# A change to a kernel

A Trainium2 kernel in raw Bass. Each change is traced through the code before it is run; then its result is given, and at the end why.

## The inputs

From the reference program:

~~~python
kernel_name = 'mk_decoder_postln_d1_seqx_r4_81aeb2'
~~~

The reference program's inputs, by name, type and shape:

~~~text
x: float32 [8, 112, 256]
ctx_1024: float32 [8, 375, 256]
mask_1x1xSxS2_ik0: int32 [1, 1, 112, 375]
L0_attn_w_qkv: float32 [256, 3072]
L0_attn_w_out: float32 [1024, 256]
L0_attn_b_out: float32 [256]
L0_xattn_Wq: float32 [256, 256]
L0_xattn_bq: float32 [256]
L0_xattn_Wk: float32 [256, 256]
L0_xattn_bk: float32 [256]
L0_xattn_Wv: float32 [256, 256]
L0_xattn_bv: float32 [256]
L0_xattn_Wo: float32 [256, 256]
L0_xattn_bo: float32 [256]
L0_ffn_up: float32 [8, 512, 256]
L0_ffn_gate: float32 [8, 512, 256]
L0_ffn_down: float32 [8, 256, 512]
L0_ffn_router: float32 [8, 256]
L0_ffn_w_up_s: float32 [512, 256]
L0_ffn_w_gate_s: float32 [512, 256]
L0_ffn_w_down_s: float32 [256, 512]
~~~

## The kernel

This version passes the check below. Parts that the changes do not touch are left out, as marked.

~~~python
from contextlib import ExitStack
import concourse.bass as bass
from concourse import mybir
dt = mybir.dt
F32, F32R, BF16, I32, U32 = dt.float32, dt.float32r, dt.bfloat16, dt.int32, dt.uint32
ALU = mybir.AluOpType
ACT = mybir.ActivationFunctionType
AX = mybir.AxisListType
B, S, C = 8, 112, 256
KC = C // 128
H = 16
D1 = 64
INNER = H * D1
# ... lines 14 to 20 stand in the diff
HT = HID // 128
T = B * S
TILE = 128
ROUTED_TILES = (T - E) // TILE + E
EPS = 1e-5
MASKED = 1e30
STRIPS = 4
GROUPS = H // STRIPS
SLOTS = B * GROUPS
RING = 2 * STRIPS
FEWEST_TILES = -(-T // TILE)
EXTRA_TILES = ROUTED_TILES - FEWEST_TILES
PAIRS = B // 2
NT = T // TILE
# ... lines 35 to 41 stand in the diff
        def sb(name, shape, d=F32):
            return ctx.enter_context(nc.sbuf_tensor(name, shape, d))
        def sem(name):
            return ctx.enter_context(nc.semaphore(name))
        def sems(name, n):
            return [sem(f"{name}_{j}") for j in range(n)]
        banks = ctx.enter_context(nc.psum_tensor("banks", [128, 8 * 512], F32))
        bank = [banks[:, j * 512:(j + 1) * 512] for j in range(8)]
        slots_x = nc.dram_tensor("slots_x", (ROUTED_TILES * TILE, C), F32, kind="Internal").ap()
        slots_s = nc.dram_tensor("slots_s", (ROUTED_TILES * TILE, C + 1), F32, kind="Internal").ap()
        ident = sb("ident", [128, 128])
        minus_half = sb("minus_half", [128, 1])
        xres = sb("xres", [128, NT, C])
        x2T = sb("x2T", [128, KC, T])
        wx = sb("wx", [128, 4, KC, C])
        cols = sb("cols", [128, 2, KC])
        rows = sb("rows", [128, 3, C])
# ... lines 59 to 67 left out
        blank = sb("blank", [128, C + 1])
# ... lines 69 to 80 left out
        v1 = [carve(INNER).rearrange("p (j n) -> p j n", j=QB) for _ in range(2)]
        qT = [carve(8 * S_PAIR).rearrange("p (k n) -> p k n", k=8) for _ in range(2)]
        kT = [carve(8 * S_PAIR).rearrange("p (k n) -> p k n", k=8) for _ in range(2)]
# ... lines 84 to 87 left out
        nm1 = sb("nm1", [128, H])
        rs1 = sb("rs1", [128, H])
        rc1 = sb("rc1", [128, H])
        mid = sb("mid", [128, 1, 2 * KC * S2])
        ctxT = mid[:, 0, :].rearrange("p (b k n) -> p b k n", b=2, k=KC)
# ... lines 93 to 104 stand in the diff
        oT2 = sb("oT2", [128, 4, S])
        o2 = sb("o2", [S, C])
        rc2 = rc1[0:S, :]
        on2T = x1T
        mask_i = sb("mask_i", [S, S2], I32)
        mask0 = sb("mask0", [S, S2])
# ... lines 111 to 114 left out
        p1_all = p2_all[:, 0:4 * QB * 128].rearrange("p (g i n) -> p g i n", g=4, i=QB)
        p1 = [p1_all[:, g] for g in range(4)]
        pT1 = [pT_all[:, g * QB * 128:(g + 1) * QB * 128].rearrange("p (j n) -> p j n", j=QB) for g in range(4)]
        SH = 4 * TILE
# ... lines 119 to 157 left out
        pause = sem("pause")
        consts = sem("consts")
        w_loaded = {n: sem(f"w_{n}") for n in ("out", "x", "small", "mask", "shared")}
        w_qk, w_v = sems("w_qk", 8), sems("w_v", 2)
        w_first, w_experts = sem("w_first"), sem("w_experts")
        xT_loaded = sems("xT_loaded", 2)
        zeroed = sem("zeroed")
        qk_pe, qk_sb, v1_pe, v1_sb = sem("qk_pe"), sem("qk_sb"), sem("v1_pe"), sem("v1_sb")
        scores1 = sems("scores1", 4)
        max1, norm1, turned1, padded1 = sem("max1"), sem("norm1"), sem("turned1"), sem("padded1")
        exp1 = sems("exp1", 4)
        rcp1 = sem("rcp1")
        pv1 = sems("pv1", 2)
        ot1 = sems("ot1", 2)
        wout1 = sem("wout1")
        xb1 = sem("xb1")
        y1, st1, ag1, ve1, rstd1, x1_done = (sem(n) for n in ("y1", "st1", "ag1", "ve1", "rstd1", "x1_done"))
        ctx_loaded = sems("ctx_loaded", 2)
# ... lines 176 to 181 stand in the diff
        scores2, max2, exp2, turn2 = sem("scores2"), sem("max2"), sem("exp2"), sem("turn2")
        pt2_act, pt2_dve = sem("pt2_act"), sem("pt2_dve")
        pv2 = sem("pv2")
        ot2 = sem("ot2")
        on_pe, rc_done, on_sb, ont_pe, ont_sb = (sem(n) for n in ("on_pe", "rc_done", "on_sb", "ont_pe", "ont_sb"))
        wo_pe = sem("wo_pe")
        y2, st2, ag2, ve2, rstd2, x2_done = (sem(n) for n in ("y2", "st2", "ag2", "ve2", "rstd2", "x2_done"))
        x2t_pe, x2t_sb = sem("x2t_pe"), sem("x2t_sb")
        lgt_sb = sem("lgt_sb")
        s_logit, s_route, s_incl, s_eload = sem("s_logit"), sem("s_route"), sem("s_incl"), sem("s_eload")
        sh_gu, sh_g, sh_h, sh_y, sh_ysb = (sem(n) for n in ("sh_gu", "sh_g", "sh_h", "sh_y", "sh_ysb"))
        scattered, tokens, shared_out = sem("scattered"), sem("tokens"), sem("shared_out")
        xs_loaded, shared_in = sem("xs_loaded"), sem("shared_in")
        xst_pe, xst_sb, gu_pe, g_sb, h_sb, ht_pe, ht_sb, yr_pe = (
            sem(n) for n in ("xst_pe", "xst_sb", "gu_pe", "g_sb", "h_sb", "ht_pe", "ht_sb", "yr_pe"))
        sum3, ids_sb, stats3, aggr3, ve3s, rstd3, done3, stored = (
            sem(n) for n in ("sum3", "ids_sb", "stats3", "aggr3", "ve3s", "rstd3", "done3", "stored"))
        PE_S1, PE_J1, PE_U1, PE_W1 = bank[0:2], bank[2:4], bank[4:8], bank[7][:, 256:512]
        U1_ALL = banks[:, 4 * 512:8 * 512].rearrange("p (c n) -> p c n", c=STRIPS)
        PE_S2, PE_V2, PE_M2 = bank[0:STRIPS], bank[5], bank[6]
        PE_T2 = (bank[4], bank[7], PE_S2[0], PE_S2[1])
        PE_L2 = PE_S2[2]
# ... lines 204 to 213 left out
        def _(sp):
# ... lines 215 to 223 left out
            for j, n in enumerate(("b_out", "bv", "bo")):
                sp.dma_start(rows[:, j, :], a[n].to_broadcast([128, C])).then_inc(w_loaded["small"], 16)
# ... lines 226 to 229 left out
            for j, n in enumerate(("wq", "wk", "wv", "wo")):
                sp.dma_start(wx[:, j], a[n]).then_inc(w_loaded["small"], 16)
            for p in range(2):
                sp.dma_start(ctxT[:, p], a["ctxT"][p]).then_inc(ctx_loaded[p], 16)
            sp.dma_start(ugs[:], a["ug"][E]).then_inc(w_loaded["shared"], 16)
            sp.dma_start(dns[:], a["dn"][E]).then_inc(w_loaded["shared"], 16)
            sp.wait_ge(consts, 3)
            for t in range(ROUTED_TILES):
                sp.dma_start(slots_x[t * TILE:(t + 1) * TILE, :], blank[:, 0:C]).then_inc(zeroed, 16)
            for t in range(ROUTED_TILES):
                sp.dma_start(slots_s[t * TILE:(t + 1) * TILE, :], blank[:]).then_inc(zeroed, 16)
            def load_ctx(b):
                sp.wait_ge(v_pe, (b - 2) * KT + KT)
                sp.dma_start(ctxT[:, b % 2], a["ctxT"][b]).then_inc(ctx_loaded[b % 2], 16)
            load_ctx(2)
            sp.wait_ge(wout1, NT)
# ... lines 246 to 250 left out
            def load_tile(t):
                sp.dma_start(xs, slots_x[bass.ds(t * TILE, TILE), :]).then_inc(xs_loaded, 16)
            def load_shared(t):
                sp.dma_start(shared_r, slots_s[bass.ds(t * TILE, TILE), :]).then_inc(shared_in, 16)
# ... lines 255 to 275 left out
        def _(g):
            g.memset(ident[:], 0.0).then_inc(consts, 1)
            g.memset(minus_half[:], -0.5).then_inc(consts, 1)
            g.memset(blank[:, 0:C], 0.0)
            g.iota(blank[:, C:C + 1], pattern=[[0, 1]], base=1 << 20, channel_multiplier=1,
                   allow_small_or_imprecise_dtypes=True).then_inc(consts, 1)
            g.wait_ge(consts, 3)
            g.affine_select(out=ident[:], in_=ident[:], compare_op=ALU.not_equal, fill=1.0, base=0,
                            pattern=[[-1, 128]], channel_multiplier=1).then_inc(consts, 1)
            g.wait_ge(consts, 4)
# ... lines 286 to 291 stand in the diff
            g.iota(steps7[:], pattern=[[TILE, 7]], base=0, channel_multiplier=0,
                   allow_small_or_imprecise_dtypes=True).then_inc(consts, 1)
# ... lines 294 to 299 left out
            def root(p, done):
                g.tensor_tensor(rstd[:, p:p + 1], veps[:, p:p + 1], minus_half[:], ALU.pow).then_inc(done, 1)
            for t in range(NT):
                if t >= 2:
                    g.wait_ge(y1, t - 1)
                g.tensor_tensor(xb[:, t % 2], xres[:, t], rows[:, 0], ALU.add).then_inc(xb1, 1)
                if t >= 1:
                    g.wait_ge(ve1, t)
                    root((t - 1) % 2, rstd1)
            g.wait_ge(ve1, NT)
            root((NT - 1) % 2, rstd1)
            def add_bo(t):
                g.wait_ge(x1_done, t + 1)
                if t < 2:
                    g.wait_ge(y1, NT)
                else:
                    g.wait_ge(y2, t - 1)
                g.tensor_tensor(xb[:, t % 2], xres[:, t], rows[:, 2], ALU.add).then_inc(xb2, 1)
            add_bo(0)
            add_bo(1)
            for t in range(NT):
                g.wait_ge(ve2, t + 1)
# ... lines 322 to 332 left out
            g.wait_ge(pv2, SLOTS)
# ... lines 334 to 355 left out
        def _(pe):
            def project_qk(n):
# ... lines 358 to 369 left out
                J = PE_J1[n % 2]
# ... lines 371 to 398 left out
            def score1(pair, b):
                pe.wait_ge(qk_sb, 8 * (b // 2) + (8 if pair else 6))
                for g in range(2):
                    if pair:
                        pe.wait_ge(exp1[g], b + 1)
                    elif b >= 1:
                        pe.wait_ge(exp1[g + 2], b)
                cols_b = slice((b % 2) * S, (b % 2 + 1) * S)
                for i in range(QB):
                    m = block1(i, b % 2 == 0)
                    at = (b % 2) * S + i * SQ
                    for strip in range(STRIPS):
                        for par in range(2):
                            r = slice(64 * par, 64 * par + 64)
                            mm = pe.matmul(PE_S1[par][SQ * strip:SQ * strip + m, i * 128:i * 128 + S],
                                           qT[b // 2 % 2][r, 4 * pair + strip, at:at + m],
                                           kT[b // 2 % 2][r, 4 * pair + strip, cols_b], start=True, stop=True)
                            if (i, strip) == (QB - 1, STRIPS - 1):
                                mm.then_inc(scores1[2 * pair + par], 1)
            def value1(pair, b):
                pe.wait_ge(turned1, b * 4 + (2 * pair + 2))
                if pair == 0:
                    pe.wait_ge(v1_sb, 2 * b + 2)
                if b >= 1:
                    pe.wait_ge(ot1[0], b)
                    pe.wait_ge(ot1[1], b)
                if b >= 2:
                    pe.wait_ge(y1, b - 1)
                for j in range(QB):
                    n = block1(j, False)
                    for par in range(2):
                        at = (2 * pair + par) * D1
                        for strip in range(STRIPS):
                            rows_s = slice(SQ * strip, SQ * strip + n)
                            mm = pe.matmul(PE_U1[strip][64 * par:64 * par + 64, pair * S:(pair + 1) * S],
                                           v1[b % 2][rows_s, j, at:at + D1], pT1[2 * pair + par][rows_s, j, 0:S],
                                           start=(j == 0), stop=(j == QB - 1))
                mm.then_inc(pv1[pair], 1)
            def out1(t):
# ... lines 438 to 441 left out
                else:
                    pe.wait_ge(y1, t)
                for k in range(8):
                    mm = pe.matmul(PE_W1[:, 0:C], oT1[:, k, t * TILE:(t + 1) * TILE], wout[:, k, :], start=(k == 0), stop=(k == 7))
                mm.then_inc(wout1, 1)
            def turn_x1(t, M=PE_M2):
                pe.wait_ge(x1_done, t + 1)
                for k in range(KC):
                    mm = pe.transpose(M[:, k * TILE:(k + 1) * TILE], xres[:, t, k * 128:(k + 1) * 128], ident[:])
                mm.then_inc(x1t_pe, 1)
            def project_q(i, M=PE_M2):
                pe.wait_ge(x1t_sb, 5 if i == 1 else min(-(-(i + 1) * S_PAIR // TILE), NT))
                for m in range(KC):
                    for k in range(KC):
                        mm = pe.matmul(M[:, m * S_PAIR:(m + 1) * S_PAIR], wx[:, 0, k, m * 128:(m + 1) * 128],
                                       x1T[:, k, i * S_PAIR:(i + 1) * S_PAIR], start=(k == 0), stop=(k == KC - 1))
                mm.then_inc(q_pe, 1)
            def project_k(m, b, M=PE_M2):
                if m == 0:
                    pe.wait_ge(ctx_loaded[b % 2], (b // 2 + 1) * 16)
                for k in range(KC):
                    mm = pe.matmul(M[:, 0:S2], wx[:, 1, k, m * 128:(m + 1) * 128], ctxT[:, b % 2, k, :],
# ... lines 464 to 471 stand in the diff
                J = PE_J1[c % 2]
                if b < B - 1 and c < 2:
                    project_v1(b + 1, c)
                elif b < B - 2:
                    project_qk(8 + 4 * b + c - 2)
                elif b == B - 2:
                    if c == 2:
                        pe.wait_ge(w_loaded["small"], 16 * 10)
                    if c < 4:
                        pe.wait_ge(v1_sb, 2 * B - 3 + c)
                        project_k(c - 2, 0, J)
                    else:
                        pe.wait_ge(k_sb, c - 3)
                        project_v(c - 4, 0, J)
                elif c < 2:
                    pe.wait_ge(v_sb, c + 1)
                    turn_x1(c, J)
                elif c == 2:
                    pe.wait_ge(x1t_sb, 1)
                    project_v(2, 0, J)
                elif c == 3:
                    project_q(0, J)
                elif c == 4:
                    pe.wait_ge(v_sb, KT)
                    project_k(0, 1, J)
                else:
# ... lines 498 to 505 stand in the diff
                project_v1(0, c)
# ... lines 507 to 525 stand in the diff
                    pe.matmul(PE_J1[0][:, 0:S], anyw, ident[0:S, 0:S], start=True, stop=True).then_inc(q_any, 1)
            def score2(n):
                b, g = n // GROUPS, n % GROUPS
# ... lines 529 to 533 left out
                else:
                    pe.wait_ge(max2, n * STRIPS)
# ... lines 536 to 539 left out
                for r in range(STRIPS):
                    rows_r = slice(32 * r, 32 * r + 32)
                    mm = pe.matmul(PE_S2[r][0:S, 0:S2], qz[rows_r, b // 2 % 2, m, par, b % 2, :], kT2[rows_r, b % 2, m, :],
                                   start=True, stop=True)
                mm.then_inc(scores2, 1)
            def turn2_(n, r):
                pe.wait_ge(exp2, n * STRIPS + r + 1)
# ... lines 547 to 549 left out
                elif n == 0 and r == 1:
                    pe.wait_ge(y1, NT)
                elif r == 0:
                    pe.wait_ge(pt2_act, n * 3 - 2)
                elif r == 1:
                    pe.wait_ge(pt2_act, n * 3 - 1)
                elif n + 1 < SLOTS:
# ... lines 557 to 563 stand in the diff
                pe.wait_ge(pt2_act, n * 3 + 3)
                pe.wait_ge(pt2_dve, n + 1)
                if g == 0:
                    pe.wait_ge(v_sb, b * KT + KT)
                    if b == 0:
                        pe.wait_ge(ot1[0], B)
# ... lines 570 to 578 stand in the diff
                for n in range(4):
                    mm = pe.transpose(M[0:S, n * 128:(n + 1) * 128], oT2[:, n, :], ident[:])
                mm.then_inc(on_pe, 1)
            def turn_on(b, M=PE_M2):
                pe.wait_ge(on_sb, b + 1)
                for k in range(KC):
                    mm = pe.transpose(M[:, k * S:(k + 1) * S], o2[:, k * 128:(k + 1) * 128], ident[0:S, 0:S])
                mm.then_inc(ont_pe, 1)
            def out2(t):
                pe.wait_ge(ont_sb, t + 2)
                for k in range(KC):
                    mm = pe.matmul(PE_M2[:, 0:C], on2T[:, k, t * TILE:(t + 1) * TILE], wx[:, 3, k, :], start=(k == 0), stop=(k == KC - 1))
                mm.then_inc(wo_pe, 1)
            def turn_x2(t, M=PE_L2):
                pe.wait_ge(x2_done, t + 1)
                for k in range(KC):
                    mm = pe.transpose(M[:, k * TILE:(k + 1) * TILE], xres[:, t, k * 128:(k + 1) * 128], ident[:])
                mm.then_inc(x2t_pe, 1)
            def between_first(g, place):
# ... lines 598 to 604 left out
                if (g, place) == (1, 2):
                    pe.wait_ge(x1t_sb, 4)
                    turn_x1(4)
                if (g, place) == (2, 0):
                    project_q(1)
                if (g, place) == (2, 2):
                    pe.wait_ge(q_sb, 2)
                    turn_x1(5)
                if (g, place) == (3, 0):
                    pe.wait_ge(x1t_sb, 6)
                    turn_x1(6)
            def between(n, place):
                b, g = n // GROUPS, n % GROUPS
                if place == 1:
                    pe.wait_ge(max2, n * STRIPS + 3)
                if b == 0:
# ... lines 621 to 627 stand in the diff
                        pe.wait_ge(ont_sb, 1)
                    else:
                        pe.wait_ge(y2, b - 2)
                    project_k(0, b + 1)
                if (g, place) == (1, 0) and 1 <= b < B - 1:
                    pe.wait_ge(k_sb, (b + 1) * KC + 1)
                    project_k(1, b + 1)
                if (g, place) == (1, 1) and b >= 3:
                    turn_x2(b - 3)
                if (g, place) == (1, 2) and b in (2, 4):
                    pe.wait_ge(k_sb, (b + 2) * KC)
                    project_q(b // 2 + 1)
                if (g, place) == (2, 0) and b >= 1:
# ... lines 641 to 644 left out
                    else:
                        pe.wait_ge(y2, B - 3)
                    turn_o(b - 1)
                if (g, place) == (2, 1) and b + 1 < B:
                    project_v(0, b + 1, PE_L2)
                if (g, place) == (3, 0) and b >= 1:
# ... lines 651 to 657 stand in the diff
                if n >= 2:
                    pe.wait_ge(pt2_act, (n - 1) * 3)
                    pe.wait_ge(pt2_dve, n - 1)
                if g == 1 and b >= 1:
                    pe.wait_ge(v_sb, b * KT + KT)
                if g == 2 and b >= 3:
                    pe.wait_ge(x2t_sb, b - 2)
                if g == 3 and b + 1 < B:
                    pe.wait_ge(v_sb, (b + 1) * KT + 1)
                if g == 0 and b >= 1:
                    pe.wait_ge(v_sb, b * KT + 2)
            for n in range(SLOTS):
# ... lines 670 to 675 left out
                    turn2_(n - 1, 2)
                    turn2_(n - 1, 3)
                between(n, 1)
# ... lines 679 to 690 stand in the diff
                    for j in range(STRIPS):
                        n = len(range(j, NT - 1, STRIPS))
                        tokens = x2T[:, k, :].rearrange("p (t n) -> p t n", n=TILE)[:, j:NT - 1:STRIPS, :]
                        mm = pe.matmul(bank[0][32 * j:32 * j + 32, 0:n * TILE].rearrange("p (t n) -> p t n", n=TILE), routerT[:, k, :], tokens,
                                       start=(k == 0), stop=(k == KC - 1))
                mm.then_inc(s_logit, 1)
            def logits_rest():
                pe.wait_ge(x2t_sb, NT)
                j = (NT - 1) % STRIPS
                for k in range(KC):
                    mm = pe.matmul(bank[7][32 * j:32 * j + 32, 0:TILE], routerT[:, k, :], x2T[:, k, (NT - 1) * TILE:T],
                                   start=(k == 0), stop=(k == KC - 1))
                mm.then_inc(s_logit, 1)
            def turn_logits(half):
                pe.wait_ge(lgt_sb, half + 1)
                n = 32 * min(STRIPS, NT - half * STRIPS)
# ... lines 707 to 709 left out
            def shared(n, part, ks=range(KC)):
                if part == 0 and n >= 2 and ks[0] == 0:
                    pe.wait_ge(sh_h, n - 1)
                grp, m = n // HT, n % HT
                for k in ks:
                    mm = pe.matmul(bank[2 + 2 * (n % 2) + part][:, 0:width(grp)], ugs[:, k, part * HID + m * 128:part * HID + (m + 1) * 128],
                                   x2T[:, k, grp * SH:grp * SH + width(grp)], start=(k == 0), stop=(k == KC - 1))
                if k == KC - 1:
                    mm.then_inc(sh_gu, 1)
            def shared_down(grp):
                pe.wait_ge(sh_h, (grp + 1) * HT)
                for n in range(width(grp) // TILE):
                    t = grp * 4 + n
                    if t >= 2:
                        pe.wait_ge(sh_ysb, t - 1)
                    for m in range(HT):
                        mm = pe.matmul(bank[6 + t % 2][:, 0:C], hTs[:, m, n * TILE:(n + 1) * TILE], dns[:, m, :],
# ... lines 727 to 741 stand in the diff
            turn_x2(NT - 1, bank[1])
            shared(1, 1, range(0, 1))
            logits_rest()
            shared(1, 1, range(1, 2))
            turn_logits(1)
            shared(2, 0)
            shared(2, 1, range(0, 1))
            pe.wait_ge(s_route, ROUTE_ONEHOT)
            pe.matmul(bank[1][:, 0:NT * E], upto, onehot.rearrange("p b e -> p (b e)"), start=True, stop=True)
            pe.matmul(bank[1][:, NT * E:2 * NT * E], ones[:], onehot.rearrange("p b e -> p (b e)"),
                      start=True, stop=True).then_inc(s_incl, 1)
            shared(2, 1, range(1, 2))
            for n in (3, 4):
                shared(n, 0)
                shared(n, 1)
# ... lines 757 to 813 left out
            def step(t, first, last):
# ... lines 815 to 821 left out
                down(t, d, first)
# ... lines 823 to 830 left out
        def _(act):
            def evac_v(c, b):
                act.wait_ge(v1_pe, 2 * b + c + 1)
                if b >= 2:
# ... lines 835 to 840 stand in the diff
                for i in range(QB):
                    n = QB * g + i
# ... lines 843 to 850 left out
            def evac_k(m, b, J=PE_M2):
                act.wait_ge(k_pe, b * KC + (m + 1))
                act.activation(kT2[:, b % 2, m, :], J[:, 0:S2], ACT.Identity, bias=cols[:, 1, m:m + 1]).then_inc(k_sb, 1)
            def evac_x1(t, M=PE_M2):
                act.wait_ge(x1t_pe, t + 1)
                act.activation(x1T[:, :, t * TILE:(t + 1) * TILE], M[:, 0:KC * TILE].rearrange("p (k n) -> p k n", k=KC),
                               ACT.Copy).then_inc(x1t_sb, 1)
            def evac_on(b):
                act.wait_ge(ont_pe, b + 1)
                act.activation(on2T[:, :, b * S:(b + 1) * S], PE_M2[:, 0:KC * S].rearrange("p (k n) -> p k n", k=KC),
                               ACT.Copy).then_inc(ont_sb, 1)
            def evac_x2(t, M=PE_L2):
                act.wait_ge(x2t_pe, t + 1)
                act.activation(x2T[:, :, t * TILE:(t + 1) * TILE], M[:, 0:KC * TILE].rearrange("p (k n) -> p k n", k=KC),
                               ACT.Copy).then_inc(x2t_sb, 1)
            act.dma_start(xT[:, 0], a["xT"][:, 0]).then_inc(xT_loaded[0], 16)
            for c in range(2):
                evac_v(c, 0)
# ... lines 869 to 891 stand in the diff
                act.wait_ge(max2, i + 1)
                act.activation(p2[i % RING], p2[i % RING], ACT.Exp, bias=nm2[:, i % H:i % H + 1], scale=-1.0).then_inc(exp2, 1)
            def evac_pt(n, r):
                i = n * STRIPS + r
# ... lines 896 to 902 stand in the diff
                if b == 0 and g >= 2:
                    evac_x1(g + 2)
                if g == 1 and 1 <= b < B - 1:
                    evac_k(0, b + 1)
            def between(n, place):
                b, g = n // GROUPS, n % GROUPS
                if (g, place) == (0, 1) and b == 0:
                    evac_x1(2)
                if (g, place) == (1, 0) and b == 0:
                    evac_x1(3)
                if (g, place) == (1, 0) and 1 <= b < B - 1:
# ... lines 914 to 921 stand in the diff
                before_exps(n)
                if n >= 1:
# ... lines 924 to 931 left out
                exps2(n, 2)
                between(n, 1)
# ... lines 934 to 941 stand in the diff
                n = 32 * ((NT - 1) % STRIPS)
                act.activation(lgT[0:n, TILE:2 * TILE], bank[0][0:n, TILE:2 * TILE], ACT.Copy).then_inc(lgt_sb, 1)
            def shared_silu(n):
                act.wait_ge(sh_gu, 2 * n + 1)
# ... lines 946 to 954 stand in the diff
            def tile_silu(t, first):
                act.wait_ge(gu_pe, t * 2 + 1)
                if not first:
                    act.wait_ge(h_sb, t)
                act.activation(gr[:], bank[2][:], ACT.Silu).then_inc(g_sb, 1)
            def evac_h(t, first):
                act.wait_ge(ht_pe, t + 1)
                if not first:
                    act.wait_ge(yr_pe, t)
                act.activation(hrT, bank[1][:].rearrange("p (k n) -> p k n", k=HT), ACT.Copy).then_inc(ht_sb, 1)
# ... lines 965 to 973 left out
        def _(v):
# ... lines 975 to 982 left out
            def rowmax(g, b):
                v.wait_ge(scores1[g], b + 1)
                if b >= 1:
                    v.wait_ge(exp1[g], b)
                v.tensor_reduce(nm1[:, QB * g:QB * g + QB], PE_S1[g % 2].rearrange("p (i n) -> p i n", i=QB)[:, :, 0:S],
                                AX.X, ALU.max, negate=True).then_inc(max1, 1)
            def normalise(g, b):
                c = slice(QB * g, QB * g + QB)
                v.wait_ge(exp1[g], b + 1)
                v.reciprocal(rc1[:, c], rs1[:, c]).then_inc(rcp1, 1)
                v.wait_ge(rcp1, b * 4 + (g + 1))
                v.tensor_tensor(p1[g][:, :, 0:S], p1[g][:, :, 0:S], rc1[:, c].unsqueeze(2).to_broadcast([128, QB, S]), ALU.mult).then_inc(norm1, 1)
            def turn_blocks(g, b):
                v.wait_ge(norm1, b * 4 + (g + 1))
                if b >= 1:
                    v.wait_ge(pv1[g // 2], b)
                elif g == 0:
# ... lines 1000 to 1009 stand in the diff
                v.sem_inc(pause, 1)
                v.bn_aggr(mv[:, p], stats[:, p]).then_inc(sa, 1)
# ... lines 1012 to 1018 stand in the diff
                v.tensor_scalar(xres[:, t], ybuf[:, p], mv[:, p, 0:1], rstd[:, p:p + 1], ALU.subtract, ALU.mult).then_inc(x1_done, 1)
            def mask_bias():
# ... lines 1021 to 1025 left out
                v.tensor_scalar(anym[:], allm[:], -1.0, 1.0, ALU.mult, ALU.add).then_inc(prep, 1)
# ... lines 1027 to 1030 left out
            def query_scale():
                v.wait_ge(q_any, 1)
                v.wait_ge(consts, 4)
                v.tensor_reduce(parity[:], ident[:].rearrange("p (a two d) -> p two a d", two=2, d=D2), AX.XY, ALU.add).then_inc(prep, 1)
                v.wait_ge(prep, 6)
                for par in range(2):
                    last = v.tensor_scalar(qscale[:, par].rearrange("p (j n) -> p j n", j=2),
                                           PE_J1[0][:, 0:S].unsqueeze(1).to_broadcast([128, 2, S]),
                                           parity[:, par:par + 1], -D2 ** -0.5, ALU.mult, ALU.mult)
                last.then_inc(prep, 1)
            def evac_q(i, M=PE_M2):
# ... lines 1042 to 1046 left out
                for m in range(KC):
                    last = v.scalar_tensor_tensor(out=qz[:, i % 2, m].rearrange("p a j n -> p a (j n)"),
                                                  in0=M[:, m * S_PAIR:(m + 1) * S_PAIR].unsqueeze(1).to_broadcast([128, 2, S_PAIR]),
# ... lines 1050 to 1058 stand in the diff
                if b < B - 2:
                    evac_qk(8 + 4 * b + c)
                elif b == B - 2 and c >= 2:
                    if c == 2:
                        v.wait_ge(v2_ones, 2)
                    evac_v(c - 2, 0, PE_J1[c - 2])
                elif b == B - 1 and c == 0:
                    evac_v(2, 0, PE_J1[0])
                elif b == B - 1 and c == 1:
                    evac_q(0, PE_J1[1])
            for b in range(B):
                rowmax(0, b)
                rowmax(1, b)
                normalise(0, b)
# ... lines 1073 to 1090 stand in the diff
                    mask_bias()
                if b == 1:
                    query_scale()
            def mask_and_max(n, r):
                i = n * STRIPS + r
                v.wait_ge(scores2, n + 1)
                if i >= RING:
                    v.wait_ge(turn2, i - RING + 1)
                v.sem_inc(pause, 1)
                v.tensor_tensor_reduce(p2[i % RING], PE_S2[r][0:S, 0:S2], bias[:], 1.0, 3e38, ALU.add, ALU.min,
                                       accum_out=nm2[:, i % H:i % H + 1]).then_inc(max2, 1)
            def evac_pt2(n):
                i = n * STRIPS + STRIPS - 1
# ... lines 1104 to 1110 stand in the diff
                    v.wait_ge(on_pe, b)
                v.tensor_copy(oT2[:], PE_V2[:, 0:4 * S].rearrange("p (k n) -> p k n", k=4)).then_inc(ot2, 1)
            def normalise2(b, M=PE_M2):
                o = M[0:S, :].rearrange("p (h d) -> p h d", h=H)
                v.wait_ge(on_pe, b + 1)
                v.reciprocal(rc2[:].unsqueeze(2), o[:, :, D2:D2 + 1]).then_inc(rc_done, 1)
# ... lines 1117 to 1124 stand in the diff
                v.tensor_scalar(xres[:, t], ybuf[:, p], mv[:, p, 0:1], rstd[:, p:p + 1], ALU.subtract, ALU.mult).then_inc(x2_done, 1)
            def between(n, place):
                b, g = n // GROUPS, n % GROUPS
                if n == 0 and place == 3:
                    ln1_a(NT - 1)
# ... lines 1130 to 1138 stand in the diff
                    evac_q(b // 2 + 1)
                if (g, place) == (2, 2) and b == 0:
                    evac_q(1)
                if (g, place) == (2, 0) and b >= 1:
                    evac_ot(b - 1)
                if (g, place) == (2, 4) and b >= 1:
                    normalise2(b - 1)
                if (g, place) == (2, 3) and b + 1 < B:
                    evac_v(0, b + 1, PE_L2)
                if (g, place) == (3, 3) and b + 1 < B:
                    evac_v(1, b + 1, PE_L2)
            for n in range(SLOTS):
# ... lines 1151 to 1155 left out
                between(n, 2)
                mask_and_max(n, 3)
                if n >= 1:
# ... lines 1159 to 1169 stand in the diff
                v.wait_ge(sh_g, k + 1)
                v.wait_ge(sh_gu, 2 * k + 2)
                v.tensor_tensor(hTs[:, k % HT, 0:width(k // HT)], gs[:, 0:width(k // HT)], bank[3 + 2 * (k % 2)][:, 0:width(k // HT)], ALU.mult).then_inc(sh_h, 1)
# ... lines 1173 to 1179 left out
            rest = slice(32 * ((NT - 1) % STRIPS), 32 * ((NT - 1) % STRIPS) + 32)
            v.tensor_copy(lgT[rest, TILE:2 * TILE], bank[7][rest, 0:TILE]).then_inc(lgt_sb, 1)
            v.wait_ge(s_logit, 3)
            chain(v.tensor_copy(logit, bank[6][:, 0:NT * 32].rearrange("p (b e) -> p b e", b=NT)[:, :, 0:E]))
# ... lines 1184 to 1204 left out
            for e in range(E):
                if e == 0:
                    v.tensor_copy(ends[:, 1:2], ntile[:, 0:1]).then_inc(s_eload, 1)
                else:
                    v.wait_ge(s_eload, e)
                    v.tensor_tensor(ends[:, e + 1:e + 2], ends[:, e:e + 1], ntile[:, e:e + 1], ALU.add).then_inc(s_eload, 1)
# ... lines 1211 to 1227 left out
            def shared_sum(b):
                v.wait_ge(sh_y, b + 1)
                v.tensor_tensor(ysh[:, b, 0:C], bank[6 + b % 2][:, 0:C], xres[:, b], ALU.add).then_inc(sh_ysb, 1)
# ... lines 1231 to 1237 left out
            def evac_x(t, first):
# ... lines 1239 to 1241 left out
                v.tensor_copy(xsT, bank[0][:, 0:KC * 128].rearrange("p (k n) -> p k n", k=KC)).then_inc(xst_sb, 1)
            def product(t, first):
# ... lines 1244 to 1247 left out
                v.tensor_tensor(hr[:], gr[:], bank[4][:], ALU.mult).then_inc(h_sb, 1)
            def finish(t, first, p=0):
# ... lines 1250 to 1253 left out
                v.tensor_tensor(zr, bank[6][:, 0:C], shared_r[:, 0:C], ALU.add).then_inc(sum3, 1)
# ... lines 1255 to 1263 left out
                v.tensor_scalar(ve3[:, p:p + 1], mv3[:, 1:2], EPS, None, ALU.add).then_inc(ve3s, 1)
# ... lines 1265 to 1329 left out
~~~

## The check

Each version is built for the chip and then run in the instruction-level simulator with its race detector on. The run must end, and the outputs must be finite and agree with the reference within bounds. A version can fail by a data race, a semaphore race, a deadlock, NaN or inf, wrong values, a read of memory that it has not written, or a refusal by the build. The simulator fills memory that was never written with NaN and refuses most reads of bytes that still belong to an earlier tile. The race detector takes semaphore waits and drains, with what follows from them, as order. Queue order serves between TensorE's matmuls and transposes, except in the row-tile case below; on another engine it does not order a compute instruction's write after an earlier compute instruction's read, whatever the distance. It also counts as data races, when nothing orders them, two engines on one PSUM bank and 32-partition quadrant, reads included; two matmuls from different row tiles of one tiling mode into one bank and quadrant; and two Pool instructions in which different Q7 cores both read or both write the same 16 partitions, the cores being counted from each operand's start partition. A wait on an engine's compute instruction covers its earlier compute instructions. Most reads of SBUF or PSUM bytes last written under another tensor's name are refused, padding included.

## Change 1, to the kernel above

~~~diff
--- before.py
+++ after.py
@@ -14,7 +14,8 @@
 G1 = 4
 S2 = 375
 KT = 3
-SK = S2 // KT
+SP = S2 + S2 % 2
+KEYS = [(128 * t, min(128 * t + 128, S2)) for t in range(KT)]
 D2 = C // H
 VP = 32
 E, HID = 8, 512
@@ -35,7 +36,6 @@
 S_PAIR = 2 * S
 SQ = 32
 QB = -(-S // SQ)
-WARM = 3
 def build(nc, a, out):
     ctx = ExitStack()
     with ctx:
@@ -93,12 +93,13 @@
         kT2 = sb("kT2", [128, 2, KC, S2])
         qz = sb("qz", [128, 2, KC, 2, 2, S])
         v2_all = sb("v2", [128, 2 * KT * H * VP])
-        v2 = v2_all[0:SK, :].rearrange("p (b k h d) -> p b k h d", b=2, k=KT, h=H)
+        v2 = v2_all[:, :].rearrange("p (b k h d) -> p b k h d", b=2, k=KT, h=H)
         qscale = sb("qscale", [128, 2, S_PAIR])
         parity = sb("parity", [128, 2])
         x1T = sb("x1T", [128, KC, T])
-        p2_all = sb("p2", [128, RING * S2])
-        p2 = [p2_all[0:S, j * S2:(j + 1) * S2] for j in range(RING)]
+        p2_all = sb("p2", [128, RING * SP])
+        p2_rows = p2_all[0:S, :].rearrange("p (r n) -> p r n", r=RING)
+        p2 = [p2_rows[:, j, 0:S2] for j in range(RING)]
         pT_all = sb("pT2", [128, RING * KT * S])
         pT2 = pT_all[:, :].rearrange("p (r t n) -> p r t n", r=RING, t=KT)
         nm2 = nm1[0:S, :]
@@ -176,6 +177,7 @@
         prep = sem("prep")
         q_any = sem("q_any")
         v2_ones = sem("v2_ones")
+        p2_padded = sem("p2_padded")
         xb2 = sem("xb2")
         x1t_pe, x1t_sb, q_pe, q_sb = (sem(n) for n in ("x1t_pe", "x1t_sb", "q_pe", "q_sb"))
         k_pe, k_sb, v_pe, v_sb = sem("k_pe"), sem("k_sb"), sem("v_pe"), sem("v_sb")
@@ -286,6 +288,8 @@
             g.memset(ones[:], 1.0).then_inc(consts, 1)
             g.memset(p1_all[:, :, :, S:128], 0.0).then_inc(padded1, 1)
             g.memset(v2_all[:], 0.0).then_inc(v2_ones, 1)
+            g.wait_ge(padded1, 1)
+            g.memset(p2_rows[:, :, S2:SP], 0.0).then_inc(p2_padded, 1)
             g.wait_ge(v2_ones, 1)
             g.memset(v2[:, :, :, :, D2:D2 + 1], 1.0).then_inc(v2_ones, 1)
             g.wait_ge(consts, 5)
@@ -464,8 +468,9 @@
                                    start=(k == 0), stop=(k == KC - 1))
                 mm.then_inc(k_pe, 1)
             def project_v(t, b, M=PE_M2):
+                k0, k1 = KEYS[t]
                 for k in range(KC):
-                    mm = pe.matmul(M[0:SK, 0:C], ctxT[:, b % 2, k, t * SK:(t + 1) * SK], wx[:, 2, k, :],
+                    mm = pe.matmul(M[0:k1 - k0, 0:C], ctxT[:, b % 2, k, k0:k1], wx[:, 2, k, :],
                                    start=(k == 0), stop=(k == KC - 1))
                 mm.then_inc(v_pe, 1)
             def between1(b, c):
@@ -498,8 +503,8 @@
                     pe.wait_ge(q_sb, 1)
                     project_k(1, 1, J)
             pe.wait_ge(consts, 3)
-            for _ in range(WARM):
-                pe.matmul(PE_M2[:, 0:C], blank[:, 0:128], blank[:, 0:C], start=True, stop=True)
+            for j, first in ((4, 128), (7, 80), (0, 128), (1, 80)):
+                pe.matmul(bank[j][:, first:first + C], blank[:, 0:128], blank[:, 0:C], start=True, stop=True)
             for n in range(8):
                 project_qk(n)
             for c in range(2):
@@ -507,19 +512,22 @@
             for b in range(B):
                 score1(0, b)
                 between1(b, 0)
+                between1(b, 1)
+                score1(1, b)
                 if b >= 2:
                     out1(b - 2)
-                if b < 2:
-                    between1(b, 1)
-                score1(1, b)
-                if b >= 2:
-                    between1(b, 1)
                 between1(b, 2)
                 between1(b, 3)
-                value1(0, b)
+                if b < B - 1:
+                    value1(0, b)
+                if 2 <= b < B - 1:
+                    value1(1, b)
                 between1(b, 4)
                 between1(b, 5)
-                value1(1, b)
+                if b == B - 1:
+                    value1(0, b)
+                if b < 2 or b == B - 1:
+                    value1(1, b)
                 if b == 1:
                     pe.wait_ge(prep, 5)
                     pe.wait_ge(qk_sb, 15)
@@ -557,7 +565,8 @@
                     pe.wait_ge(max2, (n + 1) * STRIPS + r - 1)
                 i = n * STRIPS + r
                 for t in range(KT):
-                    mm = pe.transpose(PE_T2[r][0:SK, t * S:(t + 1) * S], p2[i % RING][:, t * SK:(t + 1) * SK], ident[0:S, 0:S])
+                    k0, k1 = KEYS[t][0], min(KEYS[t][0] + 128, SP)
+                    mm = pe.transpose(PE_T2[r][0:k1 - k0, t * S:(t + 1) * S], p2_rows[:, i % RING, k0:k1], ident[0:S, 0:S])
                 mm.then_inc(turn2, 1)
             def value2(n):
                 b, g = n // GROUPS, n % GROUPS
@@ -570,9 +579,10 @@
                     else:
                         pe.wait_ge(ot2, b)
                 for t in range(KT):
+                    n_keys = KEYS[t][1] - KEYS[t][0]
                     for r in range(STRIPS):
-                        mm = pe.matmul(PE_V2[VP * r:VP * r + VP, g * S:(g + 1) * S], v2[:, b % 2, t, g * STRIPS + r, :],
-                                       pT2[0:SK, (n * STRIPS + r) % RING, t, :], start=(t == 0), stop=(t == KT - 1))
+                        mm = pe.matmul(PE_V2[VP * r:VP * r + VP, g * S:(g + 1) * S], v2[0:n_keys, b % 2, t, g * STRIPS + r, :],
+                                       pT2[0:n_keys, (n * STRIPS + r) % RING, t, :], start=(t == 0), stop=(t == KT - 1))
                 mm.then_inc(pv2, 1)
             def turn_o(b, M=PE_M2):
                 pe.wait_ge(ot2, b + 1)
@@ -621,7 +631,7 @@
                     between_first(g, place)
                 if (g, place) == (0, 1) and b >= 1:
                     project_v(2, b, PE_L2)
-                if (g, place) == (0, 2) and 1 <= b < B - 1:
+                if (g, place) == (0, 0) and 1 <= b < B - 1:
                     if b == 1:
                         pe.wait_ge(x1t_sb, NT)
                     elif b == 2:
@@ -651,7 +661,7 @@
                     turn_on(b - 1)
                 if (g, place) == (3, 1) and b + 1 < B:
                     project_v(1, b + 1, PE_L2)
-                if (g, place) == (3, 2) and b >= 2:
+                if (g, place) == (3, 2) and 2 <= b < B - 1:
                     out2(b - 2)
             def lent_banks_back(n):
                 b, g = n // GROUPS, n % GROUPS
@@ -679,12 +689,12 @@
                 between(n, 2)
                 if n >= 2:
                     value2(n - 2)
+            out2(NT - 2)
             turn2_(SLOTS - 1, 0)
             turn2_(SLOTS - 1, 1)
-            turn_x2(NT - 2)
+            value2(SLOTS - 2)
             turn2_(SLOTS - 1, 2)
             turn2_(SLOTS - 1, 3)
-            value2(SLOTS - 2)
             def logits_first():
                 pe.wait_ge(x2t_sb, NT - 1)
                 for k in range(KC):
@@ -727,15 +737,18 @@
                                        start=(m == 0), stop=(m == HT - 1))
                     mm.then_inc(sh_y, 1)
             pe.wait_ge(w_loaded["shared"], 32)
+            pe.wait_ge(max2, SLOTS * STRIPS)
+            shared(0, 0, range(0, 1))
             value2(SLOTS - 1)
-            logits_first()
+            shared(0, 0, range(1, 2))
+            turn_x2(NT - 2, bank[1])
             pe.wait_ge(y2, NT - 1)
             turn_o(B - 1)
-            shared(0, 0, range(0, 1))
+            shared(0, 1, range(0, 1))
             turn_on(B - 1)
-            shared(0, 0, range(1, 2))
+            shared(0, 1, range(1, 2))
+            logits_first()
             out2(NT - 1)
-            shared(0, 1)
             shared(1, 0)
             pe.wait_ge(y2, NT)
             turn_logits(0)
@@ -835,6 +848,8 @@
                     act.wait_ge(pv1[1], b - 1)
                 act.activation(v1[b % 2][:, 2 * c:2 * c + 2].rearrange("p j n -> p (j n)"), PE_J1[c][:, :], ACT.Copy).then_inc(v1_sb, 1)
             def exps(g, b):
+                if (g, b) == (0, 0):
+                    act.wait_ge(p2_padded, 1)
                 act.wait_ge(max1, b * 4 + (g + 1))
                 if b >= 1:
                     act.wait_ge(turned1, b * 4 + (g - 3))
@@ -869,23 +884,19 @@
             for b in range(B):
                 exps(0, b)
                 exps(1, b)
-                if b < B - 1:
-                    evac_v(0, b + 1)
-                else:
-                    evac_x1(0, PE_J1[0])
+                for c in range(2):
+                    if b < B - 1:
+                        evac_v(c, b + 1)
+                    else:
+                        evac_x1(c, PE_J1[c])
                 exps(2, b)
-                if b < B - 1:
-                    evac_v(1, b + 1)
-                else:
-                    evac_x1(1, PE_J1[1])
                 exps(3, b)
-                if b == B - 2:
-                    for m in range(KC):
+                for m in range(KC):
+                    if b == B - 2:
                         evac_k(m, 0, PE_J1[m])
+                    if b == B - 1:
+                        evac_k(m, 1, PE_J1[m])
                 evac_o(0, b)
-                if b == B - 1:
-                    evac_k(0, 1, PE_J1[0])
-                    evac_k(1, 1, PE_J1[1])
                 evac_o(1, b)
             def exps2(n, r):
                 i = n * STRIPS + r
@@ -896,7 +907,7 @@
                 act.wait_ge(turn2, i + 1)
                 if n >= 2:
                     act.wait_ge(pv2, n - 1)
-                act.activation(pT2[0:SK, i % RING], PE_T2[r][0:SK, 0:KT * S].rearrange("p (k n) -> p k n", k=KT),
+                act.activation(pT2[:, i % RING], PE_T2[r][:, 0:KT * S].rearrange("p (k n) -> p k n", k=KT),
                                ACT.Copy).then_inc(pt2_act, 1)
             def before_exps(n):
                 b, g = n // GROUPS, n % GROUPS
@@ -914,8 +925,6 @@
                     evac_k(1, b + 1)
                 if (g, place) == (3, 0) and b == 0:
                     evac_x1(6)
-                if (g, place) == (1, 1) and b >= 3:
-                    evac_x2(b - 3)
                 if (g, place) == (3, 0) and b >= 1:
                     evac_on(b - 1)
             for n in range(SLOTS):
@@ -934,8 +943,8 @@
                 exps2(n, 3)
             evac_pt(SLOTS - 1, 0)
             evac_pt(SLOTS - 1, 1)
-            evac_x2(NT - 2)
             evac_pt(SLOTS - 1, 2)
+            evac_x2(NT - 2, bank[1])
             def evac_logits():
                 act.wait_ge(s_logit, 1)
                 act.activation(lgT[:, 0:TILE], bank[0][:, 0:TILE], ACT.Copy)
@@ -946,9 +955,9 @@
                 if n >= 1:
                     act.wait_ge(sh_h, n)
                 act.activation(gs[:, 0:width(n // HT)], bank[2 + 2 * (n % 2)][:, 0:width(n // HT)], ACT.Silu).then_inc(sh_g, 1)
-            evac_logits()
             evac_on(B - 1)
             shared_silu(0)
+            evac_logits()
             evac_x2(NT - 1, bank[1])
             for n in range(1, 2 * HT):
                 shared_silu(n)
@@ -1000,10 +1009,11 @@
                     v.wait_ge(padded1, 1)
                 v.transpose(pT1[g].rearrange("p j (i a) -> p i j a", i=QB),
                             p1[g].rearrange("p i (j a) -> p i j a", j=QB)).then_inc(turned1, 1)
-            def layernorm_a(src, done, added, b, p, sy, ss, sa, sv):
+            def add_rest(src, done, added, b, p, sy):
                 v.wait_ge(done, b + 1)
                 v.wait_ge(added, b + 1)
                 v.tensor_tensor(ybuf[:, p], src, xb[:, p], ALU.add).then_inc(sy, 1)
+            def moments(b, p, sy, ss, sa, sv):
                 v.wait_ge(sy, b + 1)
                 v.bn_stats(stats[:, p], ybuf[:, p]).then_inc(ss, 1)
                 v.wait_ge(ss, b + 1)
@@ -1012,7 +1022,8 @@
                 v.wait_ge(sa, b + 1)
                 v.tensor_scalar(veps[:, p:p + 1], mv[:, p, 1:2], EPS, None, ALU.add).then_inc(sv, 1)
             def ln1_a(t):
-                layernorm_a(PE_W1[:, 0:C], wout1, xb1, t, t % 2, y1, st1, ag1, ve1)
+                add_rest(PE_W1[:, 0:C], wout1, xb1, t, t % 2, y1)
+                moments(t, t % 2, y1, st1, ag1, ve1)
             def ln1_b(t):
                 p = t % 2
                 v.wait_ge(rstd1, t + 1)
@@ -1050,9 +1061,10 @@
                                                   scalar=cols[:, 0, m:m + 1], in1=qscale[:], op0=ALU.add, op1=ALU.mult)
                 last.then_inc(q_sb, 1)
             def evac_v(t, b, M=PE_M2):
+                n_keys = KEYS[t][1] - KEYS[t][0]
                 v.wait_ge(v_pe, b * KT + (t + 1))
-                v.tensor_tensor(v2[:, b % 2, t, :, 0:D2], M[0:SK, 0:C].rearrange("p (h d) -> p h d", h=H),
-                                rows[0:SK, 1, :].rearrange("p (h d) -> p h d", h=H), ALU.add).then_inc(v_sb, 1)
+                v.tensor_tensor(v2[0:n_keys, b % 2, t, :, 0:D2], M[0:n_keys, 0:C].rearrange("p (h d) -> p h d", h=H),
+                                rows[0:n_keys, 1, :].rearrange("p (h d) -> p h d", h=H), ALU.add).then_inc(v_sb, 1)
             for n in range(8):
                 evac_qk(n)
             def drain1(b, c):
@@ -1073,18 +1085,22 @@
                 turn_blocks(0, b)
                 normalise(1, b)
                 turn_blocks(1, b)
+                rowmax(2, b)
+                rowmax(3, b)
+                if b < 2:
+                    drain1(b, 0)
+                normalise(2, b)
+                turn_blocks(2, b)
                 if b >= 2:
                     ln1_a(b - 2)
-                rowmax(2, b)
-                rowmax(3, b)
+                    drain1(b, 0)
+                else:
+                    drain1(b, 1)
+                normalise(3, b)
+                turn_blocks(3, b)
                 if b >= 2:
                     ln1_b(b - 2)
-                drain1(b, 0)
-                normalise(2, b)
-                turn_blocks(2, b)
-                drain1(b, 1)
-                normalise(3, b)
-                turn_blocks(3, b)
+                    drain1(b, 1)
                 drain1(b, 2)
                 drain1(b, 3)
                 if b == 0:
@@ -1104,7 +1120,7 @@
                 v.wait_ge(turn2, i + 1)
                 if n >= 2:
                     v.wait_ge(pv2, n - 1)
-                v.tensor_copy(pT2[0:SK, i % RING], PE_T2[STRIPS - 1][0:SK, 0:KT * S].rearrange("p (k n) -> p k n", k=KT)).then_inc(pt2_dve, 1)
+                v.tensor_copy(pT2[:, i % RING], PE_T2[STRIPS - 1][:, 0:KT * S].rearrange("p (k n) -> p k n", k=KT)).then_inc(pt2_dve, 1)
             def evac_ot(b):
                 v.wait_ge(pv2, GROUPS * (b + 1))
                 if b >= 1:
@@ -1117,8 +1133,14 @@
                 v.wait_ge(rc_done, b + 1)
                 v.tensor_tensor(o2[:].rearrange("p (h d) -> p h d", h=H), o[:, :, 0:D2],
                                 rc2[:].unsqueeze(2).to_broadcast([S, H, D2]), ALU.mult).then_inc(on_sb, 1)
+            def ln2_add(t):
+                add_rest(PE_M2[:, 0:C], wo_pe, xb2, t, t % 2, y2)
             def ln2_a(t):
-                layernorm_a(PE_M2[:, 0:C], wo_pe, xb2, t, t % 2, y2, st2, ag2, ve2)
+                moments(t, t % 2, y2, st2, ag2, ve2)
+            def evac_x2(t, M=PE_L2):
+                v.wait_ge(x2t_pe, t + 1)
+                v.tensor_copy(x2T[:, :, t * TILE:(t + 1) * TILE],
+                              M[:, 0:KC * TILE].rearrange("p (k n) -> p k n", k=KC)).then_inc(x2t_sb, 1)
             def ln2_b(t):
                 p = t % 2
                 v.wait_ge(rstd2, t + 1)
@@ -1130,9 +1152,13 @@
                 if n == 1 and place == 1:
                     ln1_b(NT - 1)
                 if (g, place) == (0, 0) and b >= 3:
-                    ln2_a(b - 3)
+                    ln2_add(b - 3)
                 if (g, place) == (0, 3) and b >= 1:
                     evac_v(2, b, PE_L2)
+                if (g, place) == (0, 4) and b >= 3:
+                    ln2_a(b - 3)
+                if (g, place) == (1, 3) and b >= 3:
+                    evac_x2(b - 3)
                 if (g, place) == (1, 0) and b >= 3:
                     ln2_b(b - 3)
                 if (g, place) == (1, 4) and b in (2, 4):
@@ -1159,11 +1185,13 @@
                     evac_pt2(n - 1)
                 between(n, 3)
                 between(n, 4)
+            ln2_add(NT - 2)
             ln2_a(NT - 2)
+            evac_pt2(SLOTS - 1)
             ln2_b(NT - 2)
-            evac_pt2(SLOTS - 1)
             evac_ot(B - 1)
             normalise2(B - 1)
+            ln2_add(NT - 1)
             ln2_a(NT - 1)
             ln2_b(NT - 1)
             def shared_product(k):
~~~

### Trace

1. The diff, hunk by hunk.
 - Constants: `SK`=125 goes. `SP`=376, `KEYS`=(0,128),(128,256),(256,375). `WARM` goes.
 - SBUF: `v2` spans 128 partitions. `p2_all` grows from 3000 to 3008 columns; `p2_rows` gives slots of 376.
 - Semaphore `p2_padded`; a Pool memset of column 375 of each slot.
 - `project_v`: unequal key blocks.
 - Warm matmuls move from bank 6 to banks 4, 7, 0, 1.
 - First attention: PE order, `value1` pairs.
 - `turn2_`, `value2`: new block sizes.
 - `project_k(0,b+1)` moves from (0,2) to (0,0); `out2(NT-2)` moves after the loop.
 - PE tail: `shared(0,0)` earlier, `turn_x2(5)` into bank 1, `logits_first` later.
 - ACT: `exps` waits `p2_padded`; evacuation order; 128-row `evac_pt`; `evac_x2` leaves the loop.
 - DVE: layer norm split, `drain1` and `ln1` order, `evac_v` sizes, 128-row `evac_pt2`, in-loop `evac_x2`, tail order.

2. Key blocks. `project_v` writes 128, 128 and 119 rows; `evac_v` reads those rows plus `rows[0:n_keys]`, loaded on 128 partitions. `value2` contracts over `n_keys` rows of `v2` and `pT2`. 128+128+119=375, so each key counts once. The ones column is memset on all 128 partitions. Values agree.

3. Is the pad column written before `turn2_` reads it? Block 2 reads `p2_rows[:, slot, 256:376]`, 120 columns. Column 375 of slot j sits at 376j+375: 375, 751, 1127, 1503, 1879 lie inside `p1_all` (2048 columns), as does no later one; 2255, 2631, 3007 hold only the memset. The first five hold the memset or finite first-attention values. A transposed column reaches only output row 119, which `value2` skips (`0:119`). Finite and unused.

4. Does that memset race with `p1`? It waits `padded1`≥1, so it follows the other Pool memset. ACT waits `p2_padded`≥1 before `exps(0,0)`; DVE reaches `p1` only after `exp1`, PE reaches `p2` only after `exp2`. Both inherit the order. Pool waits for nothing of ACT here, so no cycle.

5. Are the 128-row PSUM reads all written? `evac_pt` reads `PE_T2[r][:, 0:336]`. Blocks 0 and 1 write 128 rows at columns 0:224; block 2 writes rows 0:120 at 224:336. Rows 120:128 at 224:336 come from the warm matmuls: banks 4 and 0 at 128:384, banks 7 and 1 at 80:336. All four cover 224:336 with zeros. Later `start=True` matmuls clear bits, not data, as the Trainium skill's PSUM page states. `blank` is ready by `wait_ge(consts, 3)`. `banks` is one tensor, so no name change.

6. First attention, b=0. PE: score1(0), v1(1,0), v1(1,1), score1(1), qk 8, qk 9, value1(0), qk 10, qk 11, value1(1). ACT drains both v1 halves before exps(2), and both were issued before score1(1). DVE drains qk 8 and 9 before turned1=4; value1(0) needs only turned1≥2. No cycle. At b=1, `qk_sb`≥15 needs index 14, drained at c=2, before `query_scale`.

7. b=3. `value1(1,3)` now follows `value1(0,3)` before qk 22 and 23. It needs turned1≥16. DVE before that: `ln1_a(1)` needs wout1≥2, and `out1(1)` was issued earlier; `drain1(3,0)` needs qk 20, issued at `between1(3,2)`. `drain1(3,1)` comes after `turn_blocks(3)`. No wait points at the later work. Bank 7: `value1` waits y1≥2, which ends DVE's read of `PE_W1`.

8. Does `evac_o(0,b)` read banks 4 to 7 while `value1(1,b)` writes them? The wait inside `evac_o` is left out. `value1(1,b)` has the same waits in both versions, none on `evac_o(0,b)`, so moving it changes no ordering edge between them.

9. b=6: k blocks at c=2, 3 need v1_sb≥15, 16, supplied by `evac_v(0,7)` and `(1,7)`. Then c=4 waits k_sb≥1, and ACT evacuates k before `evac_o`. b=7: turn_x1 0, 1 need v_sb≥1, 2 from the b=6 drains. c=4 needs v_sb≥3 from `drain1(7,0)`, which follows `ln1_a(5)`, whose `out1(5)` is issued. c=5 needs q_sb≥1 from `drain1(7,1)`; it needs exps(3,7), ahead of ACT's k evacuations. Runs through.

10. `project_k(0,b+1)` at (0,0) into bank 6. b=1: x1t_sb≥7, last bank-6 read at b=0. b=2: ont_sb≥1. b=3: y2≥1 from `ln2_add(0)`, DVE place (0,0), fed by `out2(0)` at b=2. `ctx_loaded` for b+1 depends on v_pe≥3b, already issued. `kT2` is overwritten only after k_pe, behind the previous batch's scores. The `y2` step still precedes the rest, at the same place (0,0) as before.

11. `ybuf` reuse on DVE: queue order does not serve write after read. `ln2_add(t)` at b=t+3 waits wo_pe; `out2(t)` was issued after `turn_x2(t-1)`, which waited x2_done≥t. That covers `ln2_b(t-2)`. In `ln1`, PE waits on `turned1` between the two uses give the cover.

12. `evac_x2` on DVE at (1,3): `turn_x2(b-3)` is issued at (1,1), x2_done comes from `ln2_b` at (1,0). The g=2 loan-back waits x2t_sb≥b-2. Both are placed without a cycle. At b=7 PE has seen x2t_sb≥5, so tiles 0 to 4 are complete before ACT adds steps 6 and 7. Two incrementing engines are thus ordered.

13. Tail. `out2(5)` waits ont_sb≥7 (`evac_on(6)`). `value2(30)` needs pt2_act≥93, pt2_dve≥31, both from loop n=31. `shared(0,0)` reads x2T columns 0:512, tiles 0 to 3: covered by x2t_sb≥5. It writes bank 2 after max2≥128, so the last mask read has ended. Could `turn_x2(5, bank[1])` hit `evac_pt2(31)`? `value2(31)` first waits pt2_dve≥32. Bank 0 for `logits_first`: pt2_act≥96 already met, and x2t_sb≥6 comes from ACT before `evac_on(7)`.

14. Bank 3 for `shared(0,1)` is also behind max2≥128. Bank 6: `turn_o(7)` waits y2≥6. Bank 5 for `shared(1,1)`: `turn_o` waited ot2≥8. Bank 1 again for `turn_x2(6)`: x2t_sb≥6 was waited in `logits_first`. ACT order is x2(5), on(7), silu(0), logits, x2(6); PE issues their sources in a compatible order, with `turn_logits(0)` after them. `gs` is written after sh_gu≥1, hence after `value2(31)`. lgt_sb step 1 (ACT) precedes DVE's step 2 through x2t_sb≥7.

15. Operands: Pool touches SBUF only; DVE copies fp32 PSUM to SBUF; one bank per matmul. Growth is 32 bytes per partition; the total cannot be formed. Uses of `SK` or `WARM` in omitted lines cannot be seen.

16. No printed line yields a fault. The riskiest new access is the 128-row `evac_pt` read of rows 120 to 127, closed by the warm loop over `((4, 128), (7, 80), (0, 128), (1, 80))`; next is the early `shared(0, 0)`, closed by the loan-back wait x2t_sb≥5 and max2≥128. The forecast is a pass.

Verdict before the run: it passes the check (chance of passing: 85 in 100).

### Result

The version passed the check. It also gave the right result on a Trainium2 chip.

## Why change 1 passed

A near version failed with a data race:

~~~text
RaceCondition: Single-core race (core 0)
WRITE(p2) without proper synchronization with prior op WRITE(p2) which is Pool instruction #12, but this WRITE is only synchronized with Pool instructions through #10.
Prior Instruction I-222 :  PL Memset out=[dt.float32@p2_set+112:[[3008, 128], [128, 16], [1, 16]]] mode=Const constant=0  update:S[padded1]++1
Current Instruction I-224 :  PL Memset out=[dt.float32@p2_set+375:[[3008, 112], [376, 8]]] mode=Const constant=0  update:S[p2_padded]++1
~~~

From that version to this one:

~~~diff
--- before.py
+++ after.py
@@ -289,4 +289,5 @@
             g.memset(p1_all[:, :, :, S:128], 0.0).then_inc(padded1, 1)
             g.memset(v2_all[:], 0.0).then_inc(v2_ones, 1)
+            g.wait_ge(padded1, 1)
             g.memset(p2_rows[:, :, S2:SP], 0.0).then_inc(p2_padded, 1)
             g.wait_ge(v2_ones, 1)
~~~

It holds because Pool waits before it writes the pad column. `p1_all` and `p2_rows` are two views of `p2_all`. The first memset, `p1_all[:, :, :, S:128]`, zeroes columns 112 to 127 of each of 16 blocks of 128. The second writes columns 376j+375. Column 375 is 2·128+119, so it lies in both. The next four (751, 1127, 1503, 1879) fall at offsets 111, 103, 95 and 87, outside the first memset, and the last three lie past column 2048.

The near version lacks only `g.wait_ge(padded1, 1)`. Its message shows this pair: I-222, offset 112 with `[128, 16], [1, 16]`, incrementing `padded1`, and I-224, offset 375 with `[376, 8]`. I-222 is Pool instruction #12, while I-224 is synchronized only through #10. The deciding rule comes from the check and the message: Pool queue order does not order these two writes.

The four other pad columns inside `p1_all` (751, 1127, 1503 and 1879), which later hold first-attention values, are kept safe by `act.wait_ge(p2_padded, 1)` before `exps(0, 0)`.

Both operands start at partition 0, so the same Q7 core writes the shared bytes, and both values are zero. By the GPSIMD page a core starts its next share after finishing the current one, so harm on a chip is unlikely; the near version was not run there.

The trace in hindsight. The forecast was right. Step 4 decided it: it asked whether the new memset races and closed that with the `padded1` wait, the very line that the near version lacks. It did not work out that column 375 is the only shared one, and step 16 ranked the 128-row `evac_pt` read and the early `shared(0, 0)` as riskier instead. Two details are false, and neither changes the outcome. Step 14 puts `turn_logits(0)` after all the sources in its list, but PE issues it before `turn_x2(NT - 1, bank[1])`. Step 5 says that rows 120 to 127 at columns 224:336 come from the warm matmuls in all four banks. In banks 0 and 1 `score1` later overwrites 224:240 and 256:336 of those rows, and in bank 7 `out1` overwrites 256:336. The warm zeros are needed for the columns left over, so all the bytes read are still written. Step 8 rested partly on the wait left out of `evac_o`, and step 15 left the space total and hidden uses of `SK` or `WARM` open; the pass settles these for the simulator. The correct chip result covers the values there. The trace named no second fault.

To carry over. When a memset is added through another view of a shared buffer, compute which columns both views touch, and look for a semaphore wait between the two writes even when both are Pool instructions.
